# A change to a kernel

A Trainium2 kernel in raw Bass. Each change is traced through the code before it is run; then its result is given, and at the end why.

## The inputs

From the reference program:

~~~python
kernel_name = 'mk_seq_preln_d2_jaxref_r8_9b059a'
~~~

The reference program's inputs, by name, type and shape:

~~~text
L0_attn_x: bfloat16 [1, 2048, 256]
L0_attn_W_qkv: bfloat16 [256, 768]
L0_attn_b_qkv: bfloat16 [768]
L0_attn_W_out: bfloat16 [256, 256]
L0_attn_b_out: bfloat16 [256]
L0_ffn_router_w: float32 [2048, 256]
L0_ffn_router_b: float32 [2048]
L0_ffn_expert_w: float32 [8, 256, 256]
L0_ffn_expert_b: float32 [8, 256]
L1_attn_d_kv_w: float32 [64, 256]
L1_attn_d_kv_b: float32 [64]
L1_attn_u_k_w: float32 [2048, 64]
L1_attn_u_k_b: float32 [2048]
L1_attn_u_v_w: float32 [2048, 64]
L1_attn_u_v_b: float32 [2048]
L1_attn_d_q_w: float32 [64, 256]
L1_attn_d_q_b: float32 [64]
L1_attn_u_q_w: float32 [2048, 64]
L1_attn_u_q_b: float32 [2048]
L1_attn_qr_w: float32 [1024, 64]
L1_attn_qr_b: float32 [1024]
L1_attn_out_w: float32 [256, 2048]
L1_attn_out_b: float32 [256]
L1_ffn_SU_ug: float32 [256]
L1_ffn_SU_dp: float32 [1024]
L1_ffn_Wscale_ug: float32 [2048]
L1_ffn_Wscale_dp: float32 [256]
L1_ffn_W_up: float32 [1024, 256]
L1_ffn_W_gate: float32 [1024, 256]
L1_ffn_W_down: float32 [256, 1024]
~~~

## The kernel

This version passes the check below. Parts that the changes do not touch are left out, as marked.

~~~python
from contextlib import ExitStack
import concourse.bass as bass
from concourse import mybir
F32 = mybir.dt.float32
BF16 = mybir.dt.bfloat16
F32R = mybir.dt.float32r
ACT = mybir.ActivationFunctionType
ALU = mybir.AluOpType
AX_X = mybir.AxisListType.X
P = 128
BANK = 512
EPS = 1e-5
MASKED = -1e30
class Signal:
    def __init__(self, sem):
        self.sem, self.n, self.trip, self.per = sem, 0, None, 0
    def by(self, ins, step=1):
        ins.then_inc(self.sem, step)
        self.n += step
        return self.n
    def lift(self, eng):
        eng.sem_inc(self.sem, 1)
        self.n += 1
    def wait(self, eng, n=None):
        n = self.n if n is None else n
        eng.wait_ge(self.sem, n if self.trip is None else self.trip * self.per + n)
    def enter(self, trip, per):
        self.trip, self.per, self.start = trip, per, self.n
    def leave(self, trips):
        assert self.n - self.start == self.per, (self.n - self.start, self.per)
        self.n, self.trip = self.start + trips * self.per, None
def decoder_two_layers(nc, x_in, wqk, bqk, wv, bv, wout, bout, rwT, rb, ewT, eb,
# ... lines 33 to 35 left out
    T, D = x_in.shape[1], x_in.shape[2]
    NT, KD, NB = T // P, D // P, T // BANK
    NH = wqk.shape[1]
    HD = 16
    E, O = 8, D
    C = 64
    DH = 128
    INTER = wupT.shape[1]
    NI = INTER // P
    pe, dve, act, pool, sp = nc.tensor, nc.vector, nc.scalar, nc.gpsimd, nc.sync
    top = ExitStack()
    def sb(ctx, name, shape, dt=F32):
        return ctx.enter_context(nc.sbuf_tensor(name, shape, dt))
    def signal(name):
        return Signal(top.enter_context(nc.semaphore(name)))
    with top:
        psS = top.enter_context(nc.psum_tensor("psS", [P, 4 * BANK], F32))
        psT = [top.enter_context(nc.psum_tensor(f"psT{i}", [P, BANK], F32)) for i in range(2)]
        psO = top.enter_context(nc.psum_tensor("psO", [P, BANK], F32))
        psP = top.enter_context(nc.psum_tensor("psP", [P, BANK], F32))
        psTb = [t[:, :].bitcast(BF16) for t in psT]
        s_load0, s_load1, s_load2, s_load3 = (signal(f"s_load{i}") for i in range(4))
# ... lines 58 to 68 left out
        s_nm = signal("s_nm")
        s_exp = signal("s_exp")
        s_tr = signal("s_tr")
        s_te = signal("s_te")
        s_tea = signal("s_tea")
        s_pv = signal("s_pv")
# ... lines 75 to 88 left out
        def link(ins):
            s_dve.by(ins)
            s_dve.wait(dve)
        def load(sig, dst, src, eng=None):
            sig.by((eng or sp).dma_start(dst, src), 16)
        def broadcast(src):
            return src.partition_broadcast(P)
        ident = sb(top, "ident", [P, P])
# ... lines 97 to 139 left out
        def attend(tiles, per, idn, score, P2, PT, value, width, store):
            dt = F32 if per == 4 else BF16
            scored, normed = {}, {}
            def front(n):
# ... lines 144 to 146 left out
                for j in range(banks):
                    if n == 0:
                        s_exp.wait(pe)
                    elif j < -(-tiles[n - 1][1] // BANK):
                        s_exp.wait(pe, scored[n - 1][0] + j + 1)
                    s_sc.by(score(i, j, min(BANK, keys - j * BANK)))
                    w = min(BANK, keys - j * BANK)
# ... lines 154 to 156 left out
                if n >= 1:
                    s_exp.wait(dve, scored[n - 1][1])
                s_nm.by(dve.tensor_reduce(nmax[:, b:b + 1], pmax[:, 0:banks], AX_X, ALU.max, negate=True))
                return banks
            def exps(n, banks):
                b = n % 2
                i, keys = tiles[n]
                start = s_exp.n
                s_nm.wait(act)
                if n >= 2:
                    s_tr.wait(act, normed[n - 2][0])
                    s_on.wait(act, normed[n - 2][1])
                else:
                    s_tr.wait(act, self_tr[0])
                for j in range(banks):
                    w = min(BANK, keys - j * BANK)
# ... lines 173 to 175 left out
            def back(n, middle):
# ... lines 177 to 181 left out
                for q, (g0, cnt) in enumerate(groups):
                    s_exp.wait(pe, scored[n][1] if q == 0 else scored[n][0] + 1)
                    bank_free[q % 2][0].wait(pe, bank_free[q % 2][1])
                    bank = psT[q % 2][:, :] if per == 4 else psTb[q % 2]
# ... lines 186 to 192 left out
                    eng = act if use_act else dve
                    s_tr.wait(eng)
                    s_pv.wait(eng, pv_done[0])
                    src = bank[:, 0:cnt * P]
                    if use_act:
# ... lines 198 to 206 left out
                banks = -(-keys // BANK)
                s_exp.wait(dve, scored[n][1])
                link(dve.reduce_sum(rden[:, b:b + 1], den[:, b, 0:banks], AX_X))
                link(dve.reciprocal(rden[:, b:b + 1], rden[:, b:b + 1]))
                s_pv.wait(dve)
                s_on.by(dve.tensor_scalar(store(i), psO[:, b * width:(b + 1) * width], rden[:, b:b + 1], None, ALU.mult))
                normed[n] = (s_tr.n, s_on.n)
                pv_done[0] = s_pv.n
            def sums(n, q, groups, copied):
                g0, cnt = groups[q]
                b = n % 2
                copied[q][0].wait(pe, copied[q][1])
                if q == 0:
                    s_on.wait(pe, on_before[0])
                for m in range(cnt):
                    ins = pe.matmul(psO[:, b * width:(b + 1) * width], PT[:, q, m * P:(m + 1) * P], value(g0 + m),
                                    start=(g0 + m == 0), stop=(g0 + m == groups[-1][0] + groups[-1][1] - 1))
                if q == len(groups) - 1:
                    s_pv.by(ins)
                    on_before[0] = s_on.n + 1
# ... lines 227 to 240 left out
        nmax = sb(top, "nmax", [P, 2])
        den = sb(top, "den", [P, 2, 4])
        rden = sb(top, "rden", [P, 2])
        x1 = sb(first_layer, "x1", [P, NT, D], BF16)
        with ExitStack() as L:
# ... lines 246 to 261 left out
            PT = sb(L, "PT0", [P, 2, 8 * P], BF16)
# ... lines 263 to 323 left out
                def score(i, j, w):
                    last = (j + 1) * BANK >= (i + 1) * P
                    ins = pe.matmul(psS[:, j * BANK:j * BANK + w], qT[:, i * P:(i + 1) * P],
                                    kT[:, j * BANK:j * BANK + w], start=True, stop=not last)
                    if last:
                        ins = pe.matmul(psS[:, i * P:(i + 1) * P], identb[:, :], maskb[:, :], start=False, stop=True)
                    return ins
# ... lines 331 to 357 left out
        with ExitStack() as L:
            hB = sb(L, "hB", [P, NT, D], BF16)
            hBT = sb(L, "hBT", [P, KD, T], BF16)
            EO = E * O
# ... lines 362 to 374 left out
            csum = sb(L, "csum", [P, E])
            def split3(dst, src):
                for s in range(3):
                    link(dve.tensor_copy(dst[s], src))
                    if s < 2:
                        link(dve.tensor_tensor(src, src, dst[s], ALU.subtract))
# ... lines 381 to 390 left out
            to_features(hB, hBT, identb[:, :], BF16)
            def products(bank, t, parts, q, cols):
                for s in range(3):
                    for k in range(KD):
                        pe.matmul(bank, hBT[:, k, t * P:(t + 1) * P], parts[s][:, k, cols],
                                  start=(s == 0 and k == 0), stop=False)
                for s in range(3):
                    ins = pe.matmul(bank, onesb[:, :], b3[s][:, q, cols], start=False, stop=(s == 2))
                return ins
            def logits(t):
                s_lc.wait(pe)
                for j in range(4):
                    s_lg.by(products(psS[:, j * BANK:(j + 1) * BANK], t, rw3, 0, slice(j * BANK, (j + 1) * BANK)))
            def experts(t):
                s_mix.wait(pe)
                for j, bank in enumerate((psT[0], psT[1], psO, psP)):
                    s_ex.by(products(bank[:, :], t, ew3, 1, slice(j * BANK, (j + 1) * BANK)))
            logits(0)
            for t in range(NT):
# ... lines 410 to 426 left out
                link(dve.tensor_tensor(lo4[:, 3, :], lo4[:, 0, :], tmp[:, 0, :], ALU.max))
                s_gap.by(dve.tensor_tensor(gap[:, :], hi4[:, 3, :], lo4[:, 3, :], ALU.subtract))
                s_gap.wait(act)
                act.activation(w12[:, 0, :], gap[:, :], ACT.Sigmoid)
                s_sig.by(act.activation(w12[:, 1, :], gap[:, :], ACT.Sigmoid, scale=-1.0))
                best = hi4[:, 3:4, :].broadcast_to([P, E, O])
                second = lo4[:, 3:4, :].broadcast_to([P, E, O])
                dve.tensor_tensor(sel[:, :, 0, :], Lg[:, :, :], best, ALU.is_equal)
                link(dve.tensor_tensor(sel[:, :, 1, :], Lg[:, :, :], second, ALU.is_equal))
                s_sig.wait(dve)
                dve.tensor_tensor(sel[:, :, 0, :], sel[:, :, 0, :], w12[:, 0:1, :].broadcast_to([P, E, O]), ALU.mult)
                link(dve.tensor_tensor(sel[:, :, 1, :], sel[:, :, 1, :], w12[:, 1:2, :].broadcast_to([P, E, O]), ALU.mult))
                link(dve.tensor_reduce(csum[:, :], sel[:, :, :, :].rearrange("p e s o -> p e (s o)"), AX_X, ALU.add))
                for e in range(E):
                    bank = (psT[0], psT[1], psO, psP)[e // 2]
                    s_ex.wait(dve, 4 * t + e // 2 + 1)
                    prev = x1[:, t, :] if e == 0 else x2[:, t, :]
                    ins = dve.scalar_tensor_tensor(out=x2[:, t, :], in0=bank[:, (e % 2) * O:(e % 2 + 1) * O],
                                                   scalar=csum[:, e:e + 1], in1=prev, op0=ALU.mult, op1=ALU.add)
                    if e < E - 1:
                        link(ins)
# ... lines 448 to 451 left out
        with ExitStack() as L:
            SLOTS = NH + 1
            SCALE = float(DH + C) ** -0.5
            latent, rotary = slice(C, 2 * C), slice(0, C)
            lat_hi = sb(L, "lat_hi", [P, T], F32R)
            lat_lo = sb(L, "lat_lo", [P, T], F32R)
            kv_both = sb(L, "kv_both", [P, NT, 2 * C], F32R)
            BT = sb(L, "BT", [P, SLOTS, D])
            fold_hi = sb(L, "fold_hi", [C, SLOTS, C], F32R)
            fold_lo = sb(L, "fold_lo", [C, SLOTS, C], F32R)
            beta = sb(L, "beta", [P, SLOTS])
            qr_hi = [sb(L, f"qr_hi{r}", [P, SLOTS, C], F32R) for r in range(2)]
            qr_lo = [sb(L, f"qr_lo{r}", [P, SLOTS, C], F32R) for r in range(2)]
            br = [sb(L, f"br{r}", [P, SLOTS]) for r in range(2)]
            trig = sb(L, "trig", [P, T])
            load(s_load3, trig[:, :], c_trig)
            for r, src in enumerate((br1, br2)):
                for half in (rotary, latent):
                    load(s_load3, br[r][half, 0:NH], src)
            with ExitStack() as N:
                outw_s = sb(N, "outw_s", [P, NH, D])
                uv_s = sb(N, "uv_s", [P, NH, C])
                buv_s = sb(N, "buv_s", [P, NH])
                outb_s = sb(N, "outb_s", [P, D])
                blat_s = sb(N, "blat_s", [P, 1])
# ... lines 477 to 489 left out
                layernorm(x2, hC)
                to_features(hC, hCT, ident[:, :], F32)
                for j in range(NB):
                    for k in range(KD):
                        ins = pe.matmul(psS[:, j * BANK:(j + 1) * BANK], dlat_s[:, k, :], hCT[:, k, j * BANK:(j + 1) * BANK],
                                        start=(k == 0), stop=(k == KD - 1))
                s_mm.by(ins)
                s_mm.wait(dve)
                link(dve.tensor_scalar(latf, psS[:, :], blat_s[:, 0:1], None, ALU.add))
                link(dve.tensor_copy(lat_hi[:, :], latf))
                link(dve.tensor_tensor(lat_lo[:, :], latf, lat_hi[:, :].bitcast(F32), ALU.subtract))
                s_dve.wait(pe)
                for g in range(NT // 4):
                    s_ev.wait(pe)
                    for m in range(4):
                        ins = pe.transpose(psT[0][:, m * P:(m + 1) * P], latf[:, (4 * g + m) * P:(4 * g + m + 1) * P], ident[:, :])
                    s_mm.by(ins)
                    s_mm.wait(dve)
# ... lines 508 to 530 left out
            with ExitStack() as N:
# ... lines 532 to 537 left out
                load(s_load3, bq_s[:, :], bq)
                for r, src in enumerate((qr1T, qr2T)):
                    for half in (rotary, latent):
                        load(s_load3, qr_s[r][half, :, :], src)
                s_load3.wait(pe)
                s_load3.wait(dve)
                for r in range(2):
                    dve.tensor_scalar(qr_s[r][rotary, :, :], qr_s[r][rotary, :, :], SCALE, None, ALU.mult)
                    link(dve.tensor_scalar(br[r][rotary, 0:NH], br[r][rotary, 0:NH], SCALE, None, ALU.mult))
                    link(dve.tensor_copy(qr_hi[r][:, 0:NH, :], qr_s[r][:, :, :]))
                    link(dve.tensor_tensor(qr_lo[r][:, 0:NH, :], qr_s[r][:, :, :], qr_hi[r][:, 0:NH, :].bitcast(F32), ALU.subtract))
                for g in range(2):
                    bank = psT[g]
                    for m in range(8):
                        ins = pe.matmul(bank[0:C, m * C:(m + 1) * C], uq_s[:, 8 * g + m, :], uk_s[:, 8 * g + m, :],
                                        start=True, stop=True)
                    s_mm.by(ins)
                    s_mm.wait(dve)
                    heads = slice(8 * g, 8 * g + 8)
                    src = bank[0:C, :].rearrange("p (h c) -> p h c", c=C)
                    link(dve.tensor_copy(fold_hi[:, heads, :], src))
                    link(dve.tensor_tensor(fold_lo[:, heads, :], src, fold_hi[:, heads, :].bitcast(F32), ALU.subtract))
                for h in range(NH):
                    ins = pe.matmul(psP[0:C, h:h + 1], uk_s[:, h, :], bq_s[:, h:h + 1], start=True, stop=True)
                s_mm.by(ins)
                s_mm.wait(dve)
                link(dve.memset(beta[:, :], 0.0))
                link(dve.tensor_copy(beta[latent, 0:NH], psP[0:C, 0:NH]))
                link(dve.tensor_scalar(beta[latent, 0:NH], beta[latent, 0:NH], SCALE, None, ALU.mult))
                for row in (beta, *br):
                    dve.tensor_copy(row[:, NH:SLOTS], row[:, 0:1])
                for w in (fold_hi, fold_lo, *qr_hi, *qr_lo):
                    link(dve.tensor_copy(w[:, NH:SLOTS, :], w[:, 0:1, :].bitcast(F32)))
                for b in range(2):
                    dve.tensor_copy(qk_hi[b][latent, 1, :], lat_hi[latent, :].bitcast(F32))
                    link(dve.tensor_copy(qk_lo[b][latent, 1, :], lat_lo[latent, :].bitcast(F32)))
                nc.all_engine_barrier()
            wr_hi = [sb(L, f"wr_hi{r}", [P, P], F32R) for r in range(2)]
            wr_lo = [sb(L, f"wr_lo{r}", [P, P], F32R) for r in range(2)]
            fh = sb(L, "fh", [C, 2, C], F32R)
            fl = sb(L, "fl", [C, 2, C], F32R)
            rot = [sb(L, f"rot{r}", [C, 2, BANK]) for r in range(2)]
            qlat = sb(L, "qlat", [P, BANK])
            prob = sb(L, "prob", [P, 2, T])
            probT = sb(L, "probT", [P, NT, 2 * P], F32R)
            beta_h = sb(L, "beta_h", [P, 1])
            cT = sb(L, "cT", [P, P])
            part = sb(L, "part", [P, D])
            s_wt = signal("s_wt")
            s_pj = signal("s_pj")
            s_pd = signal("s_pd")
            s_qk = signal("s_qk")
            s_m0 = signal("s_m0")
            s_hi = signal("s_hi")
            s_lo = signal("s_lo")
            s_rd = signal("s_rd")
            s_ct = signal("s_ct")
            s_op = signal("s_op")
            s_aa = signal("s_aa")
            s_ac = signal("s_ac")
            s_pa = signal("s_pa")
            for w in (*wr_hi, *wr_lo):
                link(dve.tensor_scalar(w[:, :], ident[:, :], 0.0, None, ALU.mult))
            s_dve.wait(pool)
            for sig, eng in ((s_wt, pool), (s_qk, pool), (s_pj, pe), (s_op, pe), (s_pd, dve), (s_m0, dve), (s_hi, act),
                             (s_lo, dve), (s_rd, dve), (s_ct, dve), (s_ac, pool), (s_aa, act), (s_pa, act)):
                sig.lift(eng)
            def take_weights(slot):
                s_pj.wait(pool)
                s_pa.wait(pool)
                s_qk.wait(pool)
                s_ac.wait(pool)
                flat = lambda a: a.rearrange("p a n -> p (a n)")
                for r in range(2):
                    for w, src in ((wr_hi[r], qr_hi[r]), (wr_lo[r], qr_lo[r])):
                        for rows in (rotary, latent):
                            s_wt.wait(pool)
                            s_wt.by(pool.tensor_copy(w[rows, rows], flat(src[rows, slot, :])))
                for w, src in ((fh, fold_hi), (fl, fold_lo)):
                    s_wt.wait(pool)
                    s_wt.by(pool.tensor_copy(w[:, :, :], src[:, slot, :].broadcast_to([C, 2, C])))
                s_wt.wait(pool)
                s_wt.by(pool.tensor_copy(beta_h[:, :], beta[:, slot]))
            def project(piece, slot, b):
                j, kind = divmod(piece, 3)
                cols = slice(j * BANK, (j + 1) * BANK)
                s_aa.wait(pe)
                s_pa.wait(pe)
                s_pd.wait(pe)
                s_wt.wait(pe)
                if kind < 2:
                    pe.matmul(psP[:, :], wr_lo[kind][:, :], lat_hi[:, cols], start=True, stop=False)
                    pe.matmul(psP[:, :], wr_hi[kind][:, :], lat_lo[:, cols], start=False, stop=False)
                    s_pj.by(pe.matmul(psP[:, :], wr_hi[kind][:, :], lat_hi[:, cols], start=False, stop=True))
                else:
                    pe.matmul(psP[:, :], fl[:, :, :].rearrange("p a n -> p (a n)"), lat_hi[0:C, cols], start=True, stop=False)
                    pe.matmul(psP[:, :], fh[:, :, :].rearrange("p a n -> p (a n)"), lat_lo[0:C, cols], start=False, stop=False)
                    s_pj.by(pe.matmul(psP[:, :], fh[:, :, :].rearrange("p a n -> p (a n)"), lat_hi[0:C, cols], start=False, stop=True))
            def read_piece(piece, slot, b):
                j, kind = divmod(piece, 3)
                cols = slice(j * BANK, (j + 1) * BANK)
                eng = dve if kind < 2 else act
                s_pj.wait(eng)
                s_qk.wait(eng)
                if kind < 2:
                    for m, rows in enumerate((rotary, latent)):
                        ins = dve.scalar_tensor_tensor(out=rot[kind][:, m, :], in0=psP[rows, :], scalar=br[kind][rows, slot],
                                                       in1=trig[(rotary, latent)[kind], cols], op0=ALU.add, op1=ALU.mult)
                    s_pd.by(ins)
                else:
                    s_wt.wait(act)
                    act.activation(qlat[latent, :], psP[latent, :], ACT.Identity, bias=beta_h[latent, 0:1], scale=SCALE)
                    s_sc.wait(act)
                    s_pa.by(act.activation(qk_hi[b][latent, 0, cols], psP[latent, :], ACT.Identity, bias=beta_h[latent, 0:1],
                                           scale=SCALE))
                if kind == 0:
                    return
                (s_pd if kind == 1 else s_pa).wait(pool)
                s_sc.wait(pool)
                s_qk.wait(pool)
                s_ac.wait(pool)
                s_wt.wait(pool)
                if kind == 1:
                    hi, lo, whole = qk_hi[b][rotary, :, cols], qk_lo[b][rotary, :, cols], rot[0][:, :, :]
                    s_qk.by(pool.tensor_tensor(hi, whole, rot[1][:, :, :], ALU.add))
                    s_qk.wait(pool)
                    s_qk.by(pool.tensor_tensor(whole, whole, rot[1][:, :, :], ALU.add))
                    s_qk.wait(pool)
                else:
                    hi, lo, whole = qk_hi[b][latent, 0, cols], qk_lo[b][latent, 0, cols], qlat[latent, :]
                s_qk.by(pool.tensor_tensor(lo, whole, hi.bitcast(F32), ALU.subtract))
            tok = {}
            def scores(n, j):
                b, i = (n // NT) % 2, n % NT
                q, k = slice(i * P, (i + 1) * P), slice(j * BANK, (j + 1) * BANK)
                bank = psS[:, j * BANK:(j + 1) * BANK]
                s_exp.wait(pe, tok["exp"][j // 2])
                if i == 0 and j == 0:
                    s_qk.wait(pe)
                pe.matmul(bank, qk_lo[b][:, 0, q], qk_hi[b][:, 1, k], start=True, stop=False)
                pe.matmul(bank, qk_hi[b][:, 0, q], qk_lo[b][:, 1, k], start=False, stop=False)
                s_sc.by(pe.matmul(bank, qk_hi[b][:, 0, q], qk_hi[b][:, 1, k], start=False, stop=True))
            def half_max(n, half):
                s_sc.wait(dve)
                s_m0.by(dve.tensor_reduce(pmax[:, half:half + 1], psS[:, half * 2 * BANK:(half + 1) * 2 * BANK], AX_X, ALU.max))
            def row_max(n):
                s_m0.wait(dve)
                s_exp.wait(dve)
                s_nm.by(dve.tensor_reduce(nmax[:, n % 2:n % 2 + 1], pmax[:, 0:2], AX_X, ALU.max, negate=True))
            def exponentials(n):
                p = n % 2
                s_nm.wait(act)
                s_tr.wait(act, tok["tr"])
                s_rd.wait(act, tok["rd"])
                tok["exp"] = []
                for half in range(2):
                    cols = slice(half * 2 * BANK, (half + 1) * 2 * BANK)
                    tok["exp"].append(s_exp.by(act.activation(prob[:, p, cols], psS[:, cols], ACT.Exp, bias=nmax[:, p:p + 1],
                                                              scale=1.0, accum_out=den[:, p, half:half + 1])))
            def turn(n, g):
                p = n % 2
                bank = psT[g % 2][:, :]
                s_exp.wait(pe, tok["exp_now"][g // 2])
                s_lo.wait(pe, tok["lo"][g % 2])
                for m in range(4):
                    ins = pe.transpose(bank[:, m * P:(m + 1) * P], prob[:, p, (4 * g + m) * P:(4 * g + m + 1) * P], ident[:, :])
                s_tr.by(ins)
                src = bank.rearrange("p (m q) -> p m q", q=P)
                hi = probT[:, 4 * g:4 * g + 4, 0:P]
                s_tr.wait(act)
                s_pv.wait(act, tok["pv"][g])
                s_hi.by(act.copy(hi, src))
                return s_hi.n
            def low(g, hi_at):
                s_hi.wait(dve, hi_at)
                src = psT[g % 2][:, :].rearrange("p (m q) -> p m q", q=P)
                tok["lo"][g % 2] = s_lo.by(dve.tensor_tensor(probT[:, 4 * g:4 * g + 4, P:2 * P], src,
                                                             probT[:, 4 * g:4 * g + 4, 0:P].bitcast(F32), ALU.subtract))
            def context(n, g, lo_at):
                s_lo.wait(pe, lo_at)
                if g == 0:
                    s_ct.wait(pe)
                for m in range(4 * g, 4 * g + 4):
                    ins = pe.matmul(psO[:, 0:2 * P], kv_both[:, m, :], probT[:, m, :], start=(m == 0), stop=(m == NT - 1))
                tok["pv"][g] = s_pv.by(ins)
            def output(n, slot):
                i, p = n % NT, n % 2
                s_ct.wait(pe)
                s_pd.wait(pe)
                s_pa.wait(pe)
                s_op.by(pe.matmul(psP[:, 0:D], cT[:, :], BT[:, slot, :].rearrange("p a n -> p (a n)"), start=True, stop=True))
                s_op.wait(act)
                s_rd.wait(act)
                s_ac.wait(act)
                s_aa.by(act.activation(part[:, :], psP[:, 0:D], ACT.Copy, scale=rden[:, p:p + 1]))
                s_aa.wait(pool)
                s_qk.wait(pool)
                s_wt.wait(pool)
                s_ac.wait(pool)
                s_ac.by(pool.tensor_tensor(x2[:, i, :], x2[:, i, :], part[:, :], ALU.add))
            def step(n, this, before, nxt):
                i = n % NT
                piece = i - 1 if 1 <= i <= 12 else None
                tok["exp_now"] = tok["exp"]
                scores(n + 1, 0)
                scores(n + 1, 1)
                half_max(n + 1, 0)
                h0 = turn(n, 0)
                low(0, h0)
                l0 = s_lo.n
                output(n - 1, before if i == 0 else this)
                scores(n + 1, 2)
                h1 = turn(n, 1)
                scores(n + 1, 3)
                low(1, h1)
                l1 = s_lo.n
                half_max(n + 1, 1)
                row_max(n + 1)
                if piece is not None:
                    project(piece, nxt, (n // NT + 1) % 2)
                h2 = turn(n, 2)
                context(n, 0, l0)
                low(2, h2)
                l2 = s_lo.n
                h3 = turn(n, 3)
                tr_now = s_tr.n
                exponentials(n + 1)
                tok["tr"] = tr_now
                low(3, h3)
                l3 = s_lo.n
                if piece is not None:
                    read_piece(piece, nxt, (n // NT + 1) % 2)
                context(n, 1, l1)
                context(n, 2, l2)
                context(n, 3, l3)
                p = n % 2
                s_exp.wait(dve, tok["exp_now"][1])
                link(dve.reduce_sum(den[:, p, 2:3], den[:, p, 0:2], AX_X))
                tok["rd"] = s_rd.by(dve.reciprocal(rden[:, p:p + 1], den[:, p, 2:3]))
                s_pv.wait(dve)
                s_op.wait(dve)
                s_ct.by(dve.tensor_reduce(cT[:, :], psO[:, 0:2 * P].rearrange("p (s q) -> p q s", s=2), AX_X, ALU.add))
                if i == 0:
                    take_weights(nxt)
            first = slice(0, 1)
            take_weights(first)
            for piece in range(12):
                project(piece, first, 0)
                read_piece(piece, first, 0)
            tok.update(exp=[s_exp.n] * 2, tr=s_tr.n, rd=s_rd.n, lo=[s_lo.n] * 2, pv=[s_pv.n] * 4)
            for j in range(NB):
                scores(0, j)
                if j % 2:
                    half_max(0, j // 2)
            row_max(0)
            exponentials(0)
            tok["tr"] = s_tr.n
            s_rd.by(dve.memset(rden[:, :], 0.0))
            s_ct.by(dve.tensor_scalar(cT[:, :], ident[:, :], 0.0, None, ALU.mult))
            tok["rd"] = s_rd.n
            signals = (s_sc, s_exp, s_nm, s_pv, s_dve, s_tr, s_wt, s_pj, s_pd, s_pa, s_qk, s_m0, s_hi, s_lo, s_rd, s_ct,
                       s_op, s_aa, s_ac)
            PER_TILE = {s_sc: NB, s_exp: 2, s_nm: 1, s_pv: 4, s_dve: 1, s_tr: 4, s_m0: 2, s_hi: 4, s_lo: 4, s_rd: 1, s_ct: 1,
                        s_op: 1, s_aa: 1, s_ac: 1}
            PER_HEAD = {s_wt: 11, s_pj: 3 * NB, s_pd: 2 * NB, s_pa: NB, s_qk: 4 * NB}
            with nc.Fori(0, NH // 2) as pair:
                for sig in signals:
                    sig.enter(pair, 2 * NT * PER_TILE[sig] if sig in PER_TILE else 2 * PER_HEAD[sig])
                for n in range(2 * NT):
                    slot = [bass.ds(pair * 2 + n // NT + more, 1) for more in range(2)]
                    step(n, before=slot[0], this=slot[1], nxt=slot[1])
                for sig in signals:
                    sig.leave(NH // 2)
            output(2 * NT - 1, slice(NH, NH + 1))
            s_ac.wait(dve)
            nc.all_engine_barrier()
        with ExitStack() as L:
            hD = sb(L, "hD", [P, NT, D])
            hDT = sb(L, "hDT", [P, KD, T])
            had = sb(L, "had", [P, 2, P])
            wug = sb(L, "wug", [P, 2, KD, INTER])
            wdn = sb(L, "wdn", [P, NI, D])
            wugH = sb(L, "wugH", [P, 2, KD, INTER])
# ... lines 821 to 829 left out
            load(s_load4, had[:, :, :], c_had.rearrange("s p n -> p s n"))
            for u, w in enumerate((wupT, wgateT)):
                load(s_load4, wug[:, u, :, :], w.rearrange("(k p) n -> p k n", p=P))
            load(s_load4, wdn[:, :, :], wdownT.rearrange("(k p) n -> p k n", p=P))
# ... lines 834 to 839 left out
            s_load4.wait(act)
            link(dve.tensor_scalar(wsd[:, :], wsd[:, :], float(INTER) ** -0.5, None, ALU.mult))
            def minus(a, b):
                return bin(a & b).count("1") % 2
            for u in range(2):
                for k in range(KD):
                    for c in range(INTER // BANK):
                        s_ev.wait(pe)
                        cols = slice(c * BANK, (c + 1) * BANK)
                        for g in range(KD):
                            ins = pe.matmul(psO[:, :], had[:, minus(k, g), :], wug[:, u, g, cols], start=(g == 0), stop=(g == KD - 1))
                        s_mm.by(ins)
                        s_mm.wait(dve)
# ... lines 853 to 898 left out
def kernel(**inputs):
# ... lines 900 to 903 left out
    T, D = a["L0_attn_x"].shape[1:]
    NH, HD, C, DH, E = 16, 16, 64, 128, 8
    lay = {}
    lay["x"] = a["L0_attn_x"]
    W, b = a["L0_attn_W_qkv"], a["L0_attn_b_qkv"]
    wq, wk = W[:, 0:D].reshape(D, NH, HD), W[:, D:2 * D].reshape(D, NH, HD)
    lay["wqk"] = np.concatenate([wq, wq, wk], axis=2)
    bq, bk = b[0:D].reshape(NH, HD), b[D:2 * D].reshape(NH, HD)
    lay["bqk"] = np.concatenate([bq, bq, bk], axis=1).T
    lay["wv"], lay["bv"] = W[:, 2 * D:], b[2 * D:]
    lay["wout"], lay["bout"] = a["L0_attn_W_out"], a["L0_attn_b_out"]
    lay["rwT"] = a["L0_ffn_router_w"].reshape(D, E, D).transpose(2, 1, 0).reshape(D, E * D)
    lay["rb"] = a["L0_ffn_router_b"].reshape(D, E).T.reshape(1, E * D)
    lay["ewT"] = a["L0_ffn_expert_w"].transpose(2, 0, 1).reshape(D, E * D)
    lay["eb"] = a["L0_ffn_expert_b"].reshape(1, E * D)
    lay["dlatT"] = np.concatenate([a["L1_attn_d_q_w"], a["L1_attn_d_kv_w"]], axis=0).T
    lay["blat"] = np.concatenate([a["L1_attn_d_q_b"], a["L1_attn_d_kv_b"]]).reshape(2 * C, 1)
    lay["uq"], lay["uk"] = a["L1_attn_u_q_w"], a["L1_attn_u_k_w"]
    lay["bq"] = a["L1_attn_u_q_b"].reshape(NH, DH).T
    lay["uv"], lay["buv"] = a["L1_attn_u_v_w"], a["L1_attn_u_v_b"].reshape(NH, DH).T
    qr = a["L1_attn_qr_w"].reshape(NH, C // 2, 2, C)
    qb = a["L1_attn_qr_b"].reshape(NH, C // 2, 2)
    even_odd = qr.transpose(3, 0, 2, 1)
    lay["qr1T"] = even_odd.reshape(C, NH, C)
    lay["qr2T"] = even_odd[:, :, ::-1].reshape(C, NH, C)
    eo = qb.transpose(2, 1, 0)
    lay["br1"], lay["br2"] = eo.reshape(C, NH), eo[::-1].reshape(C, NH)
    lay["outwT"], lay["outb"] = a["L1_attn_out_w"].T, a["L1_attn_out_b"]
    lay["su_ug"] = a["L1_ffn_SU_ug"].reshape(-1, P).T
    lay["su_dp"] = a["L1_ffn_SU_dp"].reshape(-1, P).T
    lay["ws_ug"] = a["L1_ffn_Wscale_ug"].reshape(2, -1, P).transpose(2, 0, 1)
    lay["ws_dp"] = a["L1_ffn_Wscale_dp"]
    lay["wupT"], lay["wgateT"] = a["L1_ffn_W_up"].T, a["L1_ffn_W_gate"].T
    lay["wdownT"] = a["L1_ffn_W_down"].T
    lay["ident"] = np.eye(P, dtype=np.float32)
    lay["mask"] = np.triu(np.full((P, P), MASKED, np.float32), 1)
    had = np.ones((1, 1), np.float32)
    while had.shape[0] < P:
        had = np.block([[had, had], [had, -had]]).astype(np.float32)
    lay["had"] = np.stack([had, -had])
    freq = (1.0 / np.float32(10000.0) ** (np.arange(0, C, 2, dtype=np.float32) / np.float32(C))).astype(np.float32)
    angle = (freq[:, None] * np.arange(T, dtype=np.float32)[None, :]).astype(np.float32)
    cos, sin = np.cos(angle), np.sin(angle)
    lay["trig"] = np.concatenate([cos, cos, -sin, sin]).astype(np.float32)
    nc = bacc.Bacc("TRN2", target_bir_lowering=False, num_devices=1)
    arrays, args = {}, []
    for name, v in lay.items():
        v = np.ascontiguousarray(v)
        arrays[f"in_{name}"] = v
        args.append(nc.dram_tensor(f"in_{name}", v.shape, mybir.dt.from_np(v.dtype), kind="ExternalInput").ap())
    out = nc.dram_tensor("out_x", (1, T, D), F32, kind="ExternalOutput").ap()
    decoder_two_layers(nc, *args, out)
    r = run(nc, [arrays], core_ids=[0])
    return r.results[0]["out_x"]
~~~

## The check

Each version is built for the chip and then run in the instruction-level simulator with its race detector on. The run must end, and the outputs must be finite and agree with the reference within bounds. A version can fail by a data race, a semaphore race, a deadlock, NaN or inf, wrong values, a read of memory that it has not written, or a refusal by the build. The simulator fills memory that was never written with NaN and refuses most reads of bytes that still belong to an earlier tile. The race detector takes semaphore waits and drains, with what follows from them, as order. Queue order serves between TensorE's matmuls and transposes, except in the row-tile case below; on another engine it does not order a compute instruction's write after an earlier compute instruction's read, whatever the distance. It also counts as data races, when nothing orders them, two engines on one PSUM bank and 32-partition quadrant, reads included; two matmuls from different row tiles of one tiling mode into one bank and quadrant; and two Pool instructions in which different Q7 cores both read or both write the same 16 partitions, the cores being counted from each operand's start partition. A wait on an engine's compute instruction covers its earlier compute instructions. Most reads of SBUF or PSUM bytes last written under another tensor's name are refused, padding included.

## Change 1, to the kernel above

~~~diff
--- before.py
+++ after.py
@@ -463,8 +463,9 @@
             qr_hi = [sb(L, f"qr_hi{r}", [P, SLOTS, C], F32R) for r in range(2)]
             qr_lo = [sb(L, f"qr_lo{r}", [P, SLOTS, C], F32R) for r in range(2)]
             br = [sb(L, f"br{r}", [P, SLOTS]) for r in range(2)]
-            trig = sb(L, "trig", [P, T])
-            load(s_load3, trig[:, :], c_trig)
+            trig = sb(L, "trig", [P, 2, T])
+            for half in (rotary, latent):
+                load(s_load3, trig[half, :, :], c_trig.rearrange("r p n -> p r n"))
             for r, src in enumerate((br1, br2)):
                 for half in (rotary, latent):
                     load(s_load3, br[r][half, 0:NH], src)
@@ -576,8 +577,9 @@
             wr_lo = [sb(L, f"wr_lo{r}", [P, P], F32R) for r in range(2)]
             fh = sb(L, "fh", [C, 2, C], F32R)
             fl = sb(L, "fl", [C, 2, C], F32R)
-            rot = [sb(L, f"rot{r}", [C, 2, BANK]) for r in range(2)]
-            qlat = sb(L, "qlat", [P, BANK])
+            rot = [sb(L, f"rot{r}", [P, BANK]) for r in range(2)]
+            whole = sb(L, "whole", [C, BANK])
+            qlat = rot[1]
             prob = sb(L, "prob", [P, 2, T])
             probT = sb(L, "probT", [P, NT, 2 * P], F32R)
             beta_h = sb(L, "beta_h", [P, 1])
@@ -602,6 +604,7 @@
             for sig, eng in ((s_wt, pool), (s_qk, pool), (s_pj, pe), (s_op, pe), (s_pd, dve), (s_m0, dve), (s_hi, act),
                              (s_lo, dve), (s_rd, dve), (s_ct, dve), (s_ac, pool), (s_aa, act), (s_pa, act)):
                 sig.lift(eng)
+            s_hi.lift(act)
             def take_weights(slot):
                 s_pj.wait(pool)
                 s_pa.wait(pool)
@@ -640,10 +643,8 @@
                 s_pj.wait(eng)
                 s_qk.wait(eng)
                 if kind < 2:
-                    for m, rows in enumerate((rotary, latent)):
-                        ins = dve.scalar_tensor_tensor(out=rot[kind][:, m, :], in0=psP[rows, :], scalar=br[kind][rows, slot],
-                                                       in1=trig[(rotary, latent)[kind], cols], op0=ALU.add, op1=ALU.mult)
-                    s_pd.by(ins)
+                    s_pd.by(dve.scalar_tensor_tensor(out=rot[kind][:, :], in0=psP[:, :], scalar=br[kind][:, slot],
+                                                     in1=trig[:, kind, cols], op0=ALU.add, op1=ALU.mult))
                 else:
                     s_wt.wait(act)
                     act.activation(qlat[latent, :], psP[latent, :], ACT.Identity, bias=beta_h[latent, 0:1], scale=SCALE)
@@ -658,14 +659,16 @@
                 s_ac.wait(pool)
                 s_wt.wait(pool)
                 if kind == 1:
-                    hi, lo, whole = qk_hi[b][rotary, :, cols], qk_lo[b][rotary, :, cols], rot[0][:, :, :]
-                    s_qk.by(pool.tensor_tensor(hi, whole, rot[1][:, :, :], ALU.add))
-                    s_qk.wait(pool)
-                    s_qk.by(pool.tensor_tensor(whole, whole, rot[1][:, :, :], ALU.add))
-                    s_qk.wait(pool)
+                    for m, rows in enumerate((rotary, latent)):
+                        hi, lo = qk_hi[b][rotary, m, cols], qk_lo[b][rotary, m, cols]
+                        for dst in (hi, whole[:, :]):
+                            s_qk.wait(pool)
+                            s_qk.by(pool.tensor_tensor(dst, rot[0][rows, :], rot[1][rows, :], ALU.add))
+                        s_qk.wait(pool)
+                        s_qk.by(pool.tensor_tensor(lo, whole[:, :], hi.bitcast(F32), ALU.subtract))
                 else:
-                    hi, lo, whole = qk_hi[b][latent, 0, cols], qk_lo[b][latent, 0, cols], qlat[latent, :]
-                s_qk.by(pool.tensor_tensor(lo, whole, hi.bitcast(F32), ALU.subtract))
+                    s_qk.by(pool.tensor_tensor(qk_lo[b][latent, 0, cols], qlat[latent, :],
+                                               qk_hi[b][latent, 0, cols].bitcast(F32), ALU.subtract))
             tok = {}
             def scores(n, j):
                 b, i = (n // NT) % 2, n % NT
@@ -684,42 +687,50 @@
                 s_m0.wait(dve)
                 s_exp.wait(dve)
                 s_nm.by(dve.tensor_reduce(nmax[:, n % 2:n % 2 + 1], pmax[:, 0:2], AX_X, ALU.max, negate=True))
-            def exponentials(n):
+            def exponentials(n, half):
                 p = n % 2
-                s_nm.wait(act)
-                s_tr.wait(act, tok["tr"])
-                s_rd.wait(act, tok["rd"])
-                tok["exp"] = []
-                for half in range(2):
-                    cols = slice(half * 2 * BANK, (half + 1) * 2 * BANK)
-                    tok["exp"].append(s_exp.by(act.activation(prob[:, p, cols], psS[:, cols], ACT.Exp, bias=nmax[:, p:p + 1],
-                                                              scale=1.0, accum_out=den[:, p, half:half + 1])))
+                if half == 0:
+                    s_nm.wait(act)
+                    s_tr.wait(act, tok["tr"])
+                    s_rd.wait(act, tok["rd"])
+                cols = slice(half * 2 * BANK, (half + 1) * 2 * BANK)
+                tok["exp"][half] = s_exp.by(act.activation(prob[:, p, cols], psS[:, cols], ACT.Exp, bias=nmax[:, p:p + 1],
+                                                           scale=1.0, accum_out=den[:, p, half:half + 1]))
             def turn(n, g):
-                p = n % 2
                 bank = psT[g % 2][:, :]
                 s_exp.wait(pe, tok["exp_now"][g // 2])
                 s_lo.wait(pe, tok["lo"][g % 2])
                 for m in range(4):
-                    ins = pe.transpose(bank[:, m * P:(m + 1) * P], prob[:, p, (4 * g + m) * P:(4 * g + m + 1) * P], ident[:, :])
-                s_tr.by(ins)
-                src = bank.rearrange("p (m q) -> p m q", q=P)
-                hi = probT[:, 4 * g:4 * g + 4, 0:P]
-                s_tr.wait(act)
+                    ins = pe.transpose(bank[:, m * P:(m + 1) * P], prob[:, n % 2, (4 * g + m) * P:(4 * g + m + 1) * P],
+                                       ident[:, :])
+                tok["turned"][g] = s_tr.by(ins)
+            def high(g):
+                s_tr.wait(act, tok["turned"][g])
                 s_pv.wait(act, tok["pv"][g])
-                s_hi.by(act.copy(hi, src))
-                return s_hi.n
-            def low(g, hi_at):
-                s_hi.wait(dve, hi_at)
+                tok["hi"][g] = s_hi.by(act.copy(probT[:, 4 * g:4 * g + 4, 0:P],
+                                                psT[g % 2][:, :].rearrange("p (m q) -> p m q", q=P)))
+            def low(g):
+                s_hi.wait(dve, tok["hi"][g])
                 src = psT[g % 2][:, :].rearrange("p (m q) -> p m q", q=P)
-                tok["lo"][g % 2] = s_lo.by(dve.tensor_tensor(probT[:, 4 * g:4 * g + 4, P:2 * P], src,
-                                                             probT[:, 4 * g:4 * g + 4, 0:P].bitcast(F32), ALU.subtract))
-            def context(n, g, lo_at):
-                s_lo.wait(pe, lo_at)
+                tok["lo"][g % 2] = tok["low"][g] = s_lo.by(
+                    dve.tensor_tensor(probT[:, 4 * g:4 * g + 4, P:2 * P], src,
+                                      probT[:, 4 * g:4 * g + 4, 0:P].bitcast(F32), ALU.subtract))
+            def context(g):
+                s_lo.wait(pe, tok["low"][g])
                 if g == 0:
                     s_ct.wait(pe)
                 for m in range(4 * g, 4 * g + 4):
                     ins = pe.matmul(psO[:, 0:2 * P], kv_both[:, m, :], probT[:, m, :], start=(m == 0), stop=(m == NT - 1))
                 tok["pv"][g] = s_pv.by(ins)
+            def invert(n):
+                p = n % 2
+                s_exp.wait(dve, tok["exp_now"][1])
+                link(dve.reduce_sum(den[:, p, 2:3], den[:, p, 0:2], AX_X))
+                tok["rd"] = s_rd.by(dve.reciprocal(rden[:, p:p + 1], den[:, p, 2:3]))
+            def take_context():
+                s_pv.wait(dve)
+                s_op.wait(dve)
+                s_ct.by(dve.tensor_reduce(cT[:, :], psO[:, 0:2 * P].rearrange("p (s q) -> p q s", s=2), AX_X, ALU.add))
             def output(n, slot):
                 i, p = n % NT, n % 2
                 s_ct.wait(pe)
@@ -738,45 +749,38 @@
             def step(n, this, before, nxt):
                 i = n % NT
                 piece = i - 1 if 1 <= i <= 12 else None
-                tok["exp_now"] = tok["exp"]
+                tok["exp_now"], tok["tr"] = list(tok["exp"]), s_tr.n
+                low(2)
+                low(3)
                 scores(n + 1, 0)
                 scores(n + 1, 1)
                 half_max(n + 1, 0)
-                h0 = turn(n, 0)
-                low(0, h0)
-                l0 = s_lo.n
+                turn(n, 0)
+                high(0)
+                low(0)
+                context(2)
+                scores(n + 1, 2)
+                context(3)
+                take_context()
+                scores(n + 1, 3)
                 output(n - 1, before if i == 0 else this)
-                scores(n + 1, 2)
-                h1 = turn(n, 1)
-                scores(n + 1, 3)
-                low(1, h1)
-                l1 = s_lo.n
                 half_max(n + 1, 1)
                 row_max(n + 1)
+                turn(n, 1)
+                high(1)
+                low(1)
+                exponentials(n + 1, 0)
+                turn(n, 2)
+                high(2)
                 if piece is not None:
                     project(piece, nxt, (n // NT + 1) % 2)
-                h2 = turn(n, 2)
-                context(n, 0, l0)
-                low(2, h2)
-                l2 = s_lo.n
-                h3 = turn(n, 3)
-                tr_now = s_tr.n
-                exponentials(n + 1)
-                tok["tr"] = tr_now
-                low(3, h3)
-                l3 = s_lo.n
-                if piece is not None:
                     read_piece(piece, nxt, (n // NT + 1) % 2)
-                context(n, 1, l1)
-                context(n, 2, l2)
-                context(n, 3, l3)
-                p = n % 2
-                s_exp.wait(dve, tok["exp_now"][1])
-                link(dve.reduce_sum(den[:, p, 2:3], den[:, p, 0:2], AX_X))
-                tok["rd"] = s_rd.by(dve.reciprocal(rden[:, p:p + 1], den[:, p, 2:3]))
-                s_pv.wait(dve)
-                s_op.wait(dve)
-                s_ct.by(dve.tensor_reduce(cT[:, :], psO[:, 0:2 * P].rearrange("p (s q) -> p q s", s=2), AX_X, ALU.add))
+                exponentials(n + 1, 1)
+                context(0)
+                context(1)
+                turn(n, 3)
+                high(3)
+                invert(n)
                 if i == 0:
                     take_weights(nxt)
             first = slice(0, 1)
@@ -784,22 +788,31 @@
             for piece in range(12):
                 project(piece, first, 0)
                 read_piece(piece, first, 0)
-            tok.update(exp=[s_exp.n] * 2, tr=s_tr.n, rd=s_rd.n, lo=[s_lo.n] * 2, pv=[s_pv.n] * 4)
+            for bank in psT:
+                s_ct.by(dve.memset(bank[:, :], 0.0))
+            for part_of in range(2):
+                s_lo.by(dve.tensor_scalar(probT[:, :, part_of * P:(part_of + 1) * P], ident[:, None, :].broadcast_to([P, NT, P]),
+                                          0.0, None, ALU.mult))
+            s_rd.by(dve.memset(rden[:, :], 0.0))
+            s_lo.wait(dve)
+            s_rd.wait(dve)
+            s_ct.wait(dve)
+            tok.update(exp=[s_exp.n] * 2, tr=s_tr.n, rd=s_rd.n, turned=[0] * 4, low=[s_lo.n] * 4, lo=[s_lo.n] * 2,
+                       hi=[0, 0, s_hi.n - 1, s_hi.n], pv=[0] * 4)
+            context(0)
+            context(1)
             for j in range(NB):
                 scores(0, j)
                 if j % 2:
                     half_max(0, j // 2)
             row_max(0)
-            exponentials(0)
-            tok["tr"] = s_tr.n
-            s_rd.by(dve.memset(rden[:, :], 0.0))
-            s_ct.by(dve.tensor_scalar(cT[:, :], ident[:, :], 0.0, None, ALU.mult))
-            tok["rd"] = s_rd.n
+            exponentials(0, 0)
+            exponentials(0, 1)
             signals = (s_sc, s_exp, s_nm, s_pv, s_dve, s_tr, s_wt, s_pj, s_pd, s_pa, s_qk, s_m0, s_hi, s_lo, s_rd, s_ct,
                        s_op, s_aa, s_ac)
             PER_TILE = {s_sc: NB, s_exp: 2, s_nm: 1, s_pv: 4, s_dve: 1, s_tr: 4, s_m0: 2, s_hi: 4, s_lo: 4, s_rd: 1, s_ct: 1,
                         s_op: 1, s_aa: 1, s_ac: 1}
-            PER_HEAD = {s_wt: 11, s_pj: 3 * NB, s_pd: 2 * NB, s_pa: NB, s_qk: 4 * NB}
+            PER_HEAD = {s_wt: 11, s_pj: 3 * NB, s_pd: 2 * NB, s_pa: NB, s_qk: 7 * NB}
             with nc.Fori(0, NH // 2) as pair:
                 for sig in signals:
                     sig.enter(pair, 2 * NT * PER_TILE[sig] if sig in PER_TILE else 2 * PER_HEAD[sig])
@@ -808,6 +821,11 @@
                     step(n, before=slot[0], this=slot[1], nxt=slot[1])
                 for sig in signals:
                     sig.leave(NH // 2)
+            low(2)
+            low(3)
+            context(2)
+            context(3)
+            take_context()
             output(2 * NT - 1, slice(NH, NH + 1))
             s_ac.wait(dve)
             nc.all_engine_barrier()
@@ -944,7 +962,7 @@
     freq = (1.0 / np.float32(10000.0) ** (np.arange(0, C, 2, dtype=np.float32) / np.float32(C))).astype(np.float32)
     angle = (freq[:, None] * np.arange(T, dtype=np.float32)[None, :]).astype(np.float32)
     cos, sin = np.cos(angle), np.sin(angle)
-    lay["trig"] = np.concatenate([cos, cos, -sin, sin]).astype(np.float32)
+    lay["trig"] = np.stack([np.concatenate([cos, cos]), np.concatenate([-sin, sin])]).astype(np.float32)
     nc = bacc.Bacc("TRN2", target_bir_lowering=False, num_devices=1)
     arrays, args = {}, []
     for name, v in lay.items():
~~~

### Trace

1. Hunks, in order.
 - `trig` becomes [P, 2, T], filled by two 64-partition DMAs on `s_load3`.
 - `rot` becomes two [P, BANK] buffers; `whole` is new; `qlat` now names `rot[1]`.
 - `s_hi` gets a second lift, by act.
 - `read_piece`: one 128-partition DVE op per kind; the Pool part becomes six ops (kind 1) or one (kind 2) on `s_qk`.
 - `exponentials`, `turn`, `low`, `context` are split into halves and helpers `high`, `invert`, `take_context`, with tokens in `tok`.
 - `step` is reordered: groups 2 and 3 of tile n finish in step n+1.
 - The prologue zeroes `psT`, `probT`, `rden` and runs `context(0)`, `context(1)`.
 - `PER_HEAD[s_qk]` becomes 7*NB; an epilogue follows the loop; the host's `trig` becomes (2, 64, T).

2. Trig. The host stacks [cos, cos] and [-sin, sin], so `c_trig.rearrange("r p n -> p r n")` is [64, 2, T], matching `trig[half, :, :]`. Each half now holds both rows, so `trig[:, kind, cols]` gives kind 0 the cosines and kind 1 the sines. `s_load3.wait(dve)` comes later and counts both loads.

3. Space. With T = 2048, `trig` grows 8192 bytes, the two `rot` shrink 4096 together, `whole` adds 2048 and the old `qlat` drops 2048: +4096 net. The allocations of `qk_hi`, `qk_lo` and the constants are among the left-out lines, so no total can be formed; no refusal can be read from the printed lines.

4. `read_piece`, DVE. `out=rot[kind][:, :], in0=psP[:, :], scalar=br[kind][:, slot]` all start at partition 0, with one PSUM input. `br` was loaded into both halves. Is `rot[1]` safe as `qlat`? Kind 2 on act begins with `s_qk.wait(eng)`, after Pool's reads of kind 1; the next DVE write of `rot[1]` also passes `s_qk.wait(eng)`, after Pool read `qlat`, and Pool had waited `s_pa`. Both directions are ordered.

5. `read_piece`, Pool. Every op in the kind 1 loop is preceded by `s_qk.wait(pool)`; entry also waits `s_ac` and `s_wt`. So no two Pool instructions overlap, including those reading from partition 64 against those from 0. `whole` is written by the second add before the subtract reads it. The two inputs of each add share a start partition. Count: 2 × 3 + 1 = 7 per j, 28 per head, equal to `7 * NB`. `s_pd` remains two per j.

6. Do tokens carry over a trip inside the loop? `s_hi` starts at 2, so `hi=[0, 0, 1, 2]`. A trip adds 2 × 16 × 4 = 128; after step 31 the tokens are `hi[2]` = 129 and `hi[3]` = 130, which less 128 are 1 and 2. Trip r's step 0 therefore waits for r*128 + 1 and r*128 + 2, exactly the prior trip's last `high(2)` and `high(3)`. `pv[0]`, `pv[1]` come from prologue contexts and again from the end of step 31, in the same order. `rd` and `exp` also end at the latest counts.

7. Buffers across a middle step.
 - `psT[0]`: `turn(n, 0)` waits `lo[0]` from this step's `low(2)`, and `turn(n, 2)` waits that of `low(0)`; each `low` waits its `high`, so act's read is included.
 - `probT`: `high(g)` waits `pv[g]`, the last `context(g)`.
 - `prob`: `exponentials(n + 1, 0)` waits `tok["tr"]`, taken at step start, covering all turns of n-1.
 - `psS`: scores 2 and 3 wait `exp[1]`, still tile n's, since only `exp[0]` is replaced, and later.
 - `exp_now` is a list copy, so that mutation does not leak.

8. `psO` and `psP`. `take_context` waits `s_pv` (context 3) and `s_op`; `context(0)` waits `s_ct` before starting a new sum. `output` waits `s_ct`, whose chain runs through `low(3)` and the prior step's `high(3)`, later on act than the prior `s_aa` read of `psP`. No engine pair meets on those banks.

9. Deadlock? PE order is scores 0 and 1, turn 0, context 2, scores 2, context 3, scores 3, output, turns 1 and 2, project, contexts 0 and 1, turn 3. `output` needs DVE's `take_context`, behind half_max 0 and `low(0)`, which need only scores 1 and act's `high(0)`. `context(1)` needs `low(1)`, needing scores 3 and turn 1, both earlier on PE. `high(3)` is last on act and only the next step waits for it. There is no cycle.

10. Prologue. Both `psT` banks and all of `probT` are written, and DVE waits `s_lo`, `s_rd`, `s_ct` before step 0 reads them. Step 0's `cT` is zero, and `rden` is zero, so the dummy output adds zero to tile 15.

11. Epilogue. `leave` sets `self.n` to 2 + 8 × 128 = 1026 and `self.trip` to None. `low(2)` then runs `s_hi.wait(dve, tok["hi"][2])`. Does that token hold the final count? `tok` is not shifted by `leave`: it is still 129. With `self.trip is None`, `wait` emits `eng.wait_ge(self.sem, 129)`, where the last tile's `high(2)` brings the semaphore to 1025. `low(3)` likewise waits 130 rather than 1026. Both thresholds were met at the end of the first of eight trips.

12. Does anything else order it? DVE's last waits in step 31 are `low(1)`'s on `high(1)` and `invert`'s on `exp_now[1]`, which is `exponentials(31, 1)`, issued in step 30. Neither covers `turn(31, 2)` on PE, `high(2)`, `turn(31, 3)` or `high(3)` on act, all later on their queues. `turn(31, 3)` even follows `context(1)`, which itself waits for `low(1)`. No barrier is printed between the loop and `low(2)`; `nc.all_engine_barrier()` comes only after `output`. Whether `Fori` synchronises engines on exit is not shown, and the counts multiplied by trip suggest it is not relied on.

13. The consequence: DVE reads `psT[0]` and `psT[1]` while PE may transpose into them and act may read the same banks, and it reads `probT` hi columns that act is writing. The Trainium skill's PSUM page says two engines on the same bank and quadrant collide, reads included. The later `context(2)` and `context(3)` wait on these `low` counts with proper final values, so they do not repair the order.

14. Weighing. The steady loop, counts and prologue close. The one fault is the stale `hi` token after the loop, and it lies on every schedule because the wait is already satisfied. Wrong values for the last tile could follow, but the race detector should report the unordered accesses first. The remaining doubts are unseen space and a possible barrier in `Fori`. The forecast is a data race at the epilogue's `low(2)`.

Verdict before the run: it fails with a data race (chance of passing: 14 in 100).

### Result

The version failed with a data race.

~~~text
PsumBankConflict: PSUM bank conflict (core 0): DVE READ(psT0) and the earlier PE WRITE(psT0) both use PSUM bank 4, partitions 0-31, and nothing orders them: the earlier instruction is PE instruction #18948 and engine DVE is only synchronized with PE instructions through #18944.
Prior Instruction I-11623 :  PE Matmult out=[dt.float32@psT0_set+384:[[512, 128], [1, 128]]] in=[dt.float32@ident_set:[[128, 128], [1, 128]], dt.float32@prob_set+3456:[[4096, 128], [1, 128]]] start_tensor_calc=True stop_tensor_calc=True is_transpose=True tile_size=(128, 128) tile_position=(0, 0)  update:S[s_tr]++1
Current Instruction I-11673 : DVE TensorTensor wait:S[s_hi]>=129 out=[dt.float32r@probT_set+2176:[[4096, 128], [256, 4], [1, 128]]] in=[dt.float32@psT0_set:[[512, 128], [1, 512]], dt.float32@probT_set+2048:[[4096, 128], [256, 4], [1, 128]]] op=AluOpType.subtract  update:S[s_lo]++1
~~~

## Trying a fix

Step 11 found it. The message's DVE wait `S[s_hi]>=129` is the epilogue's `low(2)`; offset 3456 = 2048 + 11 * 128 makes PE #18948 the last transpose of `turn(31, 2)`. After `leave`, `tok["hi"][2]` and `tok["hi"][3]` must be 1025 and 1026; `low(3)` has the same slip.

~~~diff
--- before.py
+++ after.py
@@ -822,4 +822,5 @@
                 for sig in signals:
                     sig.leave(NH // 2)
+            tok["hi"][2:4] = [s_hi.n - 1, s_hi.n]
             low(2)
             low(3)
~~~

The final `low(2)` and `low(3)` now wait for 1025 and 1026, the last trip's `high(2)` and `high(3)`, each of which follows its transposes. The other epilogue waits use current counts or `low` tokens made after `leave`, so no other token is stale. The patch adds no increment and no space, and both counts are reached. The remaining risk is a wrong value, or a later fault in the epilogue or after it, that the conflict hid. Chance of passing: 90 in 100.

The patched version passed the check.

The run confirms that the line removes the PE and DVE conflict and that no second reported fault lay behind it; the patched version was not run on a chip. It cures the fault: `low(2)` and `low(3)` now wait for the copies whose output they read. It gives up no part of the change, and no overlap that would have been correct. The conflict stopped the first run at `low(2)`, so no run tested the value 1026 alone.

## Why change 1 failed

The deciding rule, from the PSUM page of the Trainium skill, is that two engines on one bank and quadrant collide, reads included. By that page an overlap raises a collision error and can return wrong data, and even without a collision DVE could subtract unfinished data.

Before the change, each `low` took the count its own `turn` had just returned, in the same step, and after the loop only `output` ran, on current counts.

The trace in hindsight. The forecast was right. Step 11 decided it and its counts recount. Step 12's account of what DVE waited for also holds.

One reason in step 7 is false: `exp[1]` is replaced too, by `exponentials(n + 1, 1)` in the same step. Scores 2 and 3 still wait on tile n's count because both replacements come after them in `step`, so the conclusion holds.

The result settles step 12's doubt about `Fori`: no exit ordering covers that PE write. It also settles step 3's space doubt, since the program was built and simulated; that step rested on left-out allocations. The patched version, with one added line, bears out that steps 4 to 10 hide no second fault the check reports. The `low(3)` race was not reported by the message; the same line cures it.

To carry over. When work is software-pipelined past a loop whose waits are rebased per trip, rebase to the final total every semaphore count that was stored inside the loop and orders work after it, since with more than one trip an in-trip token is satisfied too early.
